# A change to a kernel

A Trainium2 kernel in raw Bass. Each change is traced through the code before it is run; then its result is given, and at the end why.

## The inputs

The reference program's inputs, by name, type and shape:

~~~text
x: float32 [32, 64, 512]
ctx_4096: float32 [32, 64, 512]
L0_xattn_Wq: float32 [64, 64]
L0_xattn_bq: float32 [64]
L0_xattn_Wk: float32 [64, 64]
L0_xattn_bk: float32 [64]
L0_xattn_Wv: float32 [64, 64]
L0_xattn_bv: float32 [64]
L0_xattn_Wo: float32 [64, 64]
L0_xattn_bo: float32 [64]
L0_ffn_W_gate: float32 [512, 8]
L0_ffn_b_gate: float32 [8]
L0_ffn_W_e: float32 [8, 512, 512]
L0_ffn_b_e: float32 [8, 512]
L1_xattn_Wq: float32 [512, 512]
L1_xattn_Wk: float32 [512, 128]
L1_xattn_Wv: float32 [512, 128]
L1_xattn_Wo: float32 [512, 512]
L1_ffn_w_gate: float32 [1376, 512]
L1_ffn_b_gate: float32 [1376]
L1_ffn_w_up: float32 [1376, 512]
L1_ffn_b_up: float32 [1376]
L1_ffn_w_down: float32 [512, 1376]
L1_ffn_b_down: float32 [512]
~~~

## The kernel

This version passes the check below. Parts that the changes do not touch are left out, as marked.

~~~python
import concourse.bass as bass
from concourse import mybir
from collections import namedtuple
from contextlib import ExitStack
F32 = mybir.dt.float32
F32R = mybir.dt.float32r
BF16 = mybir.dt.bfloat16
I32 = mybir.dt.int32
U32 = mybir.dt.uint32
ALU = mybir.AluOpType
ACT = mybir.ActivationFunctionType
AX = mybir.AxisListType
P = 128
BATCH, SEQ, DIM = 32, 64, 512
TILES = BATCH * SEQ // P
KD = DIM // P
# ... lines 17 to 20 left out
EXPERTS = 8
# ... lines 22 to 24 left out
KVH, GROUP, HD = 8, 4, 16
SCALE1 = HD ** -0.5
INTER = 1376
NI = -(-INTER // P)
TG = 4
def after(eng, *counts, tick):
    for n, (sem, value) in enumerate(counts):
# ... lines 32 to 61 left out
    def sb(self, name, shape, dt=F32):
        return self.stack.enter_context(self.nc.sbuf_tensor(self.prefix + name, shape, dt))
    def pb(self, name):
        return self.stack.enter_context(self.nc.psum_tensor(self.prefix + name, [P, 512], F32))
    def sem(self, name):
        self.sems.append(self.stack.enter_context(self.nc.semaphore(self.prefix + name)))
        return self.sems[-1]
# ... lines 69 to 77 left out
                        first = n
def block_diagonal(ap):
    return ap[0:64, 0:64], ap[64:128, 64:128]
KV_EARLY, KV_LATE, KV_COLS, X_RING = 8, 8, P + 16 * (HD + 1), 6
SBUF_END = 229344
def layer0_phase(nc, shared, a):
    shared["layer0"] = a
def expert_phase(nc, shared, b_e):
# ... lines 86 to 94 stand in the diff
    def move_to(self, at):
        self.at = at
    def sb(self, name, shape, dt=F32):
        bytes_each = 4
        for n in shape[1:]:
            bytes_each *= n
        tensor = self.nc.alloc_sbuf_tensor_at(self.prefix + name, shape, dt, offset=self.at)
        self.at += -(-bytes_each // 32) * 32
        return tensor
# ... lines 104 to 115 left out
def first_attention(nc, shared, a, late):
    RING = 8
    GROUPS = tuple((t, 1) for t in range(TILES))
    with ExitStack() as stack:
        c = Ctx(nc, stack, "a_")
        sb, pb, sem = c.sb, c.pb, c.sem
# ... lines 122 to 125 left out
        ident = sb("ident", [P, P])
# ... lines 127 to 142 left out
        before, ones = sb("before", [P, P], BF16), sb("ones", [P, P], BF16)
        k128, below = sb("k128", [P, 8, 16]), sb("below", [P, 8, 8])
        counts, nblk, start, end = sb("counts", [P, 8]), sb("nblk", [P, 8]), sb("start", [P, 8]), sb("end", [P, 8])
# ... lines 146 to 163 left out
        v_made, v_kept, s_made, s_shifted, exp_done = sem("v_made"), sem("v_kept"), sem("s_made"), sem("s_shifted"), sem("exp_done")
# ... lines 165 to 186 left out
        def want(eng, semaphore, value):
            if value > 0:
                eng.wait_ge(semaphore, value)
# ... lines 190 to 193 left out
        def expert_weights(t):
            cols = slice(1024 * (t // 2), 1024 * (t // 2) + 1024)
            return [half[:, cols] for half in ((shared["gu_hi"], shared["gu_lo"]), shared["ex23"])[t % 2]]
        def group_ending(t):
            return next((g for g, (first, n) in enumerate(GROUPS) if first + n - 1 == t), None)
        def groups_until(t):
            return sum(first + n <= t for first, n in GROUPS)
        @block.sync
        def _(sp):
            def load_consts():
                sp.wait_ge(zeroed, 4)
                for buf, w, b, bias, loaded in ((wv, "Wv", bv, "bv", v_consts), (wo, "Wo", bo, "bo", o_consts)):
                    for half, part in enumerate(block_diagonal(buf)):
                        sp.dma_start(part, a[w]).then_inc(loaded, 16)
                        sp.dma_start(b[64 * half:64 * half + 64, :], a[bias].rearrange("(p a) -> p a", a=1)).then_inc(loaded, 16)
# ... lines 209 to 246 left out
            def store_kv(i):
                sp.wait_ge(kv_kept, i + 1)
                sp.dma_start(shared["kv"][i, :, :], kv_stage[i % 2][:, 0:KV_COLS]).then_inc(kv_stored[i % 2], 16)
# ... lines 250 to 279 left out
        def _(pool):
# ... lines 281 to 286 left out
            for buf, pattern, base in ((expert_no, [[1, 8]], 0), (region_at, [[REGION, 8]], P),
                                       (k128, [[0, 8], [P, 16]], 0), (blk, [[1, BLOCKS]], 0)):
                pool.iota(buf[:], pattern, base=base, channel_multiplier=0,
# ... lines 290 to 292 left out
            pool.memset(ident[:, :], 0.0).then_inc(ident0, 1)
# ... lines 294 to 296 left out
            pool.affine_select(out=ident[:, :], in_=ident[:, :], compare_op=ALU.not_equal, fill=1.0,
                               base=0, pattern=[[-1, P]], channel_multiplier=1).then_inc(made_const, 1)
            pool.affine_select(out=before[:, :], in_=before[:, :], compare_op=ALU.is_ge, fill=0.0,
                               base=-1, pattern=[[1, P]], channel_multiplier=-1).then_inc(made_const, 1)
            pool.affine_select(out=below[:, :, :], in_=below[:, :, :], compare_op=ALU.is_ge, fill=0.0,
                               base=-1, pattern=[[1, 8], [-1, 8]], channel_multiplier=0).then_inc(made_const, 1)
            def inverse_deviation(t, m, r, step, done):
                pool.tensor_scalar(m[:, 1:2], m[:, 1:2], EPS, None, ALU.add).then_inc(step, 1)
                pool.wait_ge(step, 2 * t + 1)
                pool.tensor_tensor(r[:, 0:1], m[:, 1:2], minus_half[:, :], ALU.pow).then_inc(step, 1)
                pool.wait_ge(step, 2 * t + 2)
                pool.tensor_scalar(r[:, 1:2], m[:, 0:1], -1.0, r[:, 0:1], ALU.mult, ALU.mult).then_inc(done, 1)
            def scale_x(t):
                pool.wait_ge(mv_ready, t + 1)
                want(pool, xn_ready, t - 1)
                inverse_deviation(t, mv[:, t % 2, :], rstd[:, t % 2, :], rs_step, rs_ready)
            def scale_x1(t):
                pool.wait_ge(mv2_ready, t + 1)
                want(pool, xn2_ready, t - 1)
                inverse_deviation(t, mv2[:, t % 2, :], rstd2[:, t % 2, :], rs2_step, rs2_ready)
# ... lines 317 to 338 left out
        def _(act):
# ... lines 340 to 345 left out
            def keep_v(t):
# ... lines 347 to 350 left out
                act.activation(v[:, t % 2, :, 0:LH], pvy[:, :].rearrange("p (h l) -> p h l", h=H0), ACT.Identity, bias=bv[:, 0:1]).then_inc(v_kept, 1)
            def norm_x(t):
                act.wait_ge(rs_ready, t + 1)
                want(act, q_made, t - 1)
                act.activation(xn[:, t % 2, :], x[t % RING], ACT.Identity, scale=rstd[:, t % 2, 0:1], bias=rstd[:, t % 2, 1:2]).then_inc(xn_ready, 1)
            def norm_x1(t):
# ... lines 357 to 362 left out
                act.activation(xn2[:, t % RING, :], x[t % RING], ACT.Identity, scale=rstd2[:, t % 2, 0:1], bias=rstd2[:, t % 2, 1:2]).then_inc(xn2_ready, 1)
            def exponent(t):
                act.wait_ge(s_shifted, t + 1)
                act.activation(score[:, :], score[:, :], ACT.Exp, scale=SCALE0).then_inc(exp_done, 1)
# ... lines 367 to 416 left out
        def _(pe):
# ... lines 418 to 440 left out
            def make_scores(t):
                pe.wait_ge(q_kept, t + 1)
                pe.wait_ge(k_kept, t + 1)
                want(pe, s_shifted, t)
                for j in range(4):
                    for b in range(2):
                        for r in range(2):
                            rows, cols = slice(64 * r, 64 * r + 64), slice(P * j + 64 * b, P * j + 64 * b + 64)
                            mm = pe.matmul(ps[rows, cols], qT[rows, cols], kT[rows, cols], start=True, stop=True)
                mm.then_inc(s_made, 1)
            def transpose_probs(t):
                pe.wait_ge(exp_done, t + 1)
                want(pe, pt_kept, t)
                for j in range(4):
                    mm = pe.transpose(pt[:, P * j:P * j + P], score[:, P * j:P * j + P], ident[:, :])
                mm.then_inc(pt_made, 1)
            def make_attn(t):
# ... lines 458 to 460 left out
                for h in range(H0):
                    for b in range(2):
                        rows = slice(64 * b, 64 * b + 64)
                        mm = pe.matmul(po[rows, h // 4, 65 * (h % 4):65 * (h % 4) + 65], probT[rows, 64 * h:64 * h + 64],
                                       v[rows, t % 2, h, :], start=True, stop=True)
# ... lines 466 to 475 left out
            def transpose_x(t):
# ... lines 477 to 481 left out
                for j in range(4):
                    mm = pe.transpose(pk[:, P * j:P * j + P], xn2[:, t % RING, P * j:P * j + P], ident[:, :])
# ... lines 484 to 496 left out
            def make_rank(g):
                first, n = GROUPS[g]
# ... lines 499 to 506 left out
            def make_late_k(i):
# ... lines 508 to 512 left out
                elif i == 1:
                    pe.wait_ge(s_shifted, TILES)
                else:
                    pe.wait_ge(kv_kept, i - 1)
                rows = ctx_in[(i + 1) % 3].rearrange("p (k n) -> p k n", k=KD)
                for k in range(KD):
                    pe.matmul(bank[:, 0:P], wk1[:, k, :], rows[:, k, :], start=k == 0, stop=k == KD - 1)
            def make_late_v(i):
                bank, rows = kv_bank(i), ctx_in[(i + 1) % 3].rearrange("p (k n) -> p k n", k=KD)
                for k in range(KD):
                    mm = pe.matmul(bank[:, P:2 * P], rows[:, k, :], wv1[:, k, :], start=k == 0, stop=k == KD - 1)
# ... lines 524 to 561 left out
            pe.wait_ge(seen_ready, len(GROUPS))
            pe.wait_ge(ranked, len(GROUPS))
# ... lines 564 to 569 left out
        def _(dve):
# ... lines 571 to 596 left out
            def shift_scores(t):
# ... lines 598 to 600 left out
                dve.tensor_tensor(score[:, :].rearrange("p (g e) -> p g e", g=8), ps[:, :].rearrange("p (g e) -> p g e", g=8), peak, ALU.subtract).then_inc(s_shifted, 1)
# ... lines 602 to 630 left out
            def mark_experts(g):
                first, n = GROUPS[g]
# ... lines 633 to 636 left out
            def add_marks(g):
                first, n = GROUPS[g]
# ... lines 639 to 641 left out
            def add_region(g):
                n = GROUPS[g][1]
# ... lines 644 to 647 left out
            def pick_ranks(g):
                first, n = GROUPS[g]
# ... lines 650 to 654 left out
            def sum_ranks(g):
                first, n = GROUPS[g]
                dve.wait_ge(picked_ready, g + 1)
                dve.tensor_reduce(at_kept[:, first:first + n, :], picked[:, 0:n, :, :], AX.X, ALU.add).then_inc(summed_ready, 1)
            def round_ranks(g):
                first, n = GROUPS[g]
# ... lines 661 to 723 left out
            def spread(ap, rows):
                return ap.rearrange("p (x e) -> p x e", x=1).to_broadcast([P, rows, 8])
# ... lines 726 to 736 left out
            then(dve.tensor_tensor(end[:, :], start[:, :], nblk[:, :], ALU.add))
            step(dve.tensor_tensor(change[:, :], row0[:, 1:9], row0[:, 0:8], ALU.subtract))
            then(dve.tensor_scalar(shared["last"][:, :], end[:, 7:8], -1.0, None, ALU.add))
            step(dve.tensor_tensor(change[:, :], change[:, :], n128[:, :], ALU.subtract))
            then(dve.tensor_scalar(blk[:, :], blk[:, :], shared["last"][:, 0:1], None, ALU.min))
            then(dve.tensor_tensor(passed[:, :, :], each(blk[:, :], 8), spread(end[:, :], BLOCKS), ALU.is_ge))
# ... lines 743 to 754 left out
def identity(pool, buf, zeroed, made):
    pool.memset(buf[:, :], 0.0).then_inc(zeroed, 1)
    pool.wait_ge(zeroed, 1)
    pool.affine_select(out=buf[:, :], in_=buf[:, :], compare_op=ALU.not_equal, fill=1.0,
                       base=0, pattern=[[-1, P]], channel_multiplier=1).then_inc(made, 1)
def experts(nc, shared, b_e, late):
    RING = 4
    with ExitStack() as stack:
        c = Ctx(nc, stack, "b_")
        sb, pb, sem = c.sb, c.pb, c.sem
        bias, ident = sb("bias", [P, EXPERTS * DIM]), sb("ident", [P, P])
        rows, biased, result = sb("rows", [P, RING, DIM]), sb("biased", [P, 2, DIM]), sb("result", [P, 3, DIM])
        rowsT_hi, rowsT_lo = sb("rowsT_hi", [P, 2, DIM], F32R), sb("rowsT_lo", [P, 2, DIM], F32R)
        pt, py = [pb(f"pt{i}") for i in range(2)], [pb(f"py{i}") for i in range(2)]
# ... lines 769 to 772 left out
        table, halves = shared["table"], ((shared["gu_hi"], shared["gu_lo"]), shared["ex23"])
# ... lines 774 to 776 left out
        def want(eng, semaphore, value):
            if value > 0:
                eng.wait_ge(semaphore, value)
        @block.sync
        def _(sp):
            def load(b):
                row = sp.value_load(table[0:1, 0, b:b + 1], min_val=0, max_val=EXPERTS * REGION - P)
                want(sp, t_made, b - RING + 1)
                sp.dma_start(rows[:, b % RING, :], shared["xs"][bass.ds(row, P), :]).then_inc(rows_loaded[b % RING], 16)
# ... lines 786 to 796 left out
            for b in range(BLOCKS + 6):
                if b < BLOCKS:
                    load(b)
                if b == 3:
                    sp.dma_start(bias[:, :], b_e.rearrange("e h -> (e h)").partition_broadcast(P)).then_inc(bias_loaded, 16)
# ... lines 802 to 808 left out
        def _(pool):
            identity(pool, ident, zeroed, ident_made)
        @block.tensor
        def _(pe):
            pe.wait_ge(ident_made, 1)
            def transpose_rows(b):
                pe.wait_ge(rows_loaded[b % RING], 16 * (b // RING + 1))
                want(pe, lo_kept, b - 1)
                for k in range(KD):
                    mm = pe.transpose(pt[b % 2][:, P * k:P * k + P], rows[:, b % RING, P * k:P * k + P], ident[:, :])
# ... lines 819 to 841 left out
        def _(act):
# ... lines 843 to 846 left out
            def rectify(b):
                act.wait_ge(biased_made, b + 1)
                want(act, stored[b % 3], 16 * (b // 3))
                act.activation(result[:, b % 3, :], biased[:, b % 2, :], ACT.Relu, scale=0.5).then_inc(result_made, 1)
# ... lines 851 to 856 left out
        def _(dve):
# ... lines 858 to 861 left out
            def add_bias(b):
# ... lines 863 to 867 left out
                dve.tensor_tensor(biased[:, b % 2, :], py[b % 2][:, :], bias[:, bass.ds(at, DIM)], ALU.add).then_inc(biased_made, 1)
# ... lines 869 to 873 left out
def feed_forward(nc, c, shared, a, out, given):
    TOK, GROUPS, LAST = TG * P, TILES // TG, NI - 1
    STEPS = GROUPS * NI
    TURN = {2: 0, 4: 1, 6: 2, 8: 3}
    sem, place = c.sem, Placed(nc, "d_", given.base)
    nT_hi, nT_lo = place.sb("nT_hi", [P, 2, KD, TOK], F32R), place.sb("nT_lo", [P, 2, KD, TOK], F32R)
    place.move_to(given.base + C_PLACES["y_in"] + 8 * DIM)
    hid_hi, hid = place.sb("hid_hi", [P, 2, TOK], F32R), place.sb("hid", [P, 2, TOK])
    hid_lo = place.sb("hid_lo", [P, 2, TOK], F32R)
    place.move_to(given.base + C_PLACES["kv"])
    down_hi, down_lo = place.sb("down_hi", [P, NI, DIM], F32R), place.sb("down_lo", [P, NI, DIM], F32R)
    place.move_to(max(place.at, given.base + C_PLACES["end"]))
    stage, silu = place.sb("stage", [P, 2, DIM]), place.sb("silu", [P, 2, TOK])
    b_gate, b_up, b_down = place.sb("b_gate", [P, NI]), place.sb("b_up", [P, NI]), place.sb("b_down", [P, DIM])
    ident, n_in, x_res = given.ident, given.rows, given.residuals
    pgate, pup, pdown = given.four_banks[0:2], given.four_banks[2:4], given.down_banks
    names = ("bias_loaded down_hi_made down_lo_made t_made nhi_kept nlo_kept gate_made up_made "
             "silu_made hid_made hi_made lo_made high_used down_done bank_done res_biased y_ready")
# ... lines 892 to 897 stand in the diff
    def width(i):
        return min(P, INTER - P * i)
    def bank_of(t):
        return (pgate[0], pgate[1], pup[0], pup[1])[t] if t < TG else pgate[turn_step(t) % 2]
    def turn_step(t):
        return NI * (t // TG - 1) + 2 + 2 * (t % TG)
    def load_first(sp):
        for t in range(TG):
            if t == 0:
                sp.wait_ge(given.n_stored, 16 * TG)
            sp.dma_start(n_in[:, t, :], shared["n3"][t, :, :]).then_inc(first_loaded[t], 16)
        for buf, b in ((b_gate, "b_gate"), (b_up, "b_up")):
            sp.dma_start(buf[:, 0:LAST], a[b + "_main"]).then_inc(bias_loaded, 16)
            sp.dma_start(buf[0:width(LAST), LAST:NI], a[b + "_rest"]).then_inc(bias_loaded, 16)
        sp.dma_start(b_down[:, :], a["b_down"].partition_broadcast(P)).then_inc(bias_loaded, 16)
        for i in range(2):
            sp.dma_start(stage[0:width(i), i, :], a["w_down"][P * i:P * i + width(i), :]).then_inc(down_loaded[i], 16)
# ... lines 915 to 927 stand in the diff
            sp.dma_start(stage[0:width(i), i % 2, :], a["w_down"][P * i:P * i + width(i), :]).then_inc(down_loaded[i % 2], 16)
        def store(t):
            sp.wait_ge(y_ready, t + 1)
            sp.dma_start(out_v[t, :, :], x_res[t % TG]).then_inc(stored[t % TG], 16)
        load_n(4)
# ... lines 933 to 939 stand in the diff
                load_n(6 + (i == 7))
        for g in range(GROUPS):
            if 0 < g < GROUPS - 1:
                for n in range(TG):
                    load_n(TG * (g + 1) + n)
            if g:
                for n in range(TG):
# ... lines 947 to 949 left out
        for n in range(TG):
            store(TG * (GROUPS - 1) + n)
        for n in range(TG):
            sp.wait_ge(stored[n], 16 * GROUPS)
    def gpsimd(pool):
# ... lines 955 to 957 left out
            pool.tensor_tensor(down_lo[0:w, i, :], stage[0:w, i % 2, :], down_hi[0:w, i, :].bitcast(F32), ALU.subtract).then_inc(down_lo_made, 1)
        def add_bias(t):
            if t == 0:
                pool.wait_ge(bias_loaded, 80)
            pool.wait_ge(res_loaded[t % TG], 16 * (t // TG) + 16)
            pool.tensor_tensor(x_res[t % TG], x_res[t % TG], b_down[:, :], ALU.add).then_inc(res_biased, 1)
        for i in range(NI):
# ... lines 965 to 970 stand in the diff
        if g >= 2 and n == 0:
            act.wait_ge(up_made, NI * (g - 1))
        act.activation(nT_hi[:, g % 2, :, P * n:P * n + P], bank_of(t)[:, :].rearrange("p (k n) -> p k n", k=KD), ACT.Copy).then_inc(nhi_kept, 1)
    def keep_first_high(act):
        for t in range(TG):
            keep_high_n(act, t)
    def scalar(act):
        act.wait_ge(bias_loaded, 80)
        def high_down(i):
            w = width(i)
            if i == 0:
                act.wait_ge(given.w_made, TILES)
            act.wait_ge(down_loaded[i % 2], 16 * (i // 2 + 1))
            act.activation(down_hi[0:w, i, :], stage[0:w, i % 2, :], ACT.Copy).then_inc(down_hi_made, 1)
        def gate(s):
# ... lines 986 to 990 left out
            act.activation(silu[0:w, s % 2, :], pgate[s % 2][0:w, :], ACT.Silu, bias=b_gate[0:w, i:i + 1]).then_inc(silu_made, 1)
# ... lines 992 to 995 left out
            act.wait_ge(hid_made, s + 1)
            act.activation(hid_hi[0:w, s % 2, :], hid[0:w, s % 2, :], ACT.Copy).then_inc(hi_made, 1)
        for s in range(STEPS):
            g, i = s // NI, s % NI
            gate(s)
            if g == 0:
                high_down(i)
# ... lines 1003 to 1013 stand in the diff
        mm.then_inc(t_made, 1)
    def transpose_first(pe):
        for t in range(TG):
            transpose_n(pe, t)
    def product(pe, s, which, bank, made):
        g, i = s // NI, s % NI
        w = width(i)
        if g == 0:
            if i == 0:
                pe.wait_ge(given.gu_lo, TILES - 1)
            elif i == 5:
                pe.wait_ge(given.gu_lo, TILES)
        for k in range(KD):
# ... lines 1027 to 1029 left out
            mm = pe.matmul(bank[0:w, :], gu_lo[:, cols], nT_hi[:, g % 2, k, :], start=False, stop=k == KD - 1)
# ... lines 1031 to 1042 left out
    def tensor(pe):
# ... lines 1044 to 1047 left out
        def down(s):
# ... lines 1049 to 1053 left out
            if s == 0:
                pe.wait_ge(given.x3_ready, TILES)
# ... lines 1056 to 1068 left out
        for s in range(STEPS):
# ... lines 1070 to 1074 left out
            if s % NI in TURN and s // NI + 1 < GROUPS:
                transpose_n(pe, TG * (s // NI + 1) + TURN[s % NI])
# ... lines 1077 to 1083 left out
    def vector(dve):
# ... lines 1085 to 1095 left out
        def keep_low(s):
# ... lines 1097 to 1099 left out
            elif s == 0:
                dve.wait_ge(given.gu_lo, TILES)
# ... lines 1102 to 1111 left out
        for s in range(STEPS):
# ... lines 1113 to 1115 left out
            if i in TURN and g + 1 < GROUPS:
                keep_low_n(dve, TG * (g + 1) + TURN[i])
            if i == 0 and g:
                finish(g - 1)
        finish(GROUPS - 1)
    return FeedForward(load_first, sync, gpsimd, keep_first_high, scalar, transpose_first, make_first_gate, tensor, keep_low_n, vector)
def second_attention(nc, shared, a, late, ffn_args, out):
    EARLY, RING = KV_EARLY, X_RING + 2
    GUC = 2 * KD * INTER // TILES
    with ExitStack() as stack:
        c = Ctx(nc, stack, "c_")
        base = SBUF_END - X_RING * 4 * DIM - nc.sbuf_bytes_remaining
        sb, pb, sem = Placed(nc, "c_", base).sb, c.pb, c.sem
        proj_hi, proj_lo = sb("proj_hi", [P, 2, KD * DIM], F32R), sb("proj_lo", [P, 2, KD * DIM], F32R)
        wk, wv, ctxT = late.wk, late.wv, late.ctxT
        ident, minus_half, own_head = sb("ident", [P, P]), sb("minus_half", [P, 1]), sb("own_head", [P, 2])
# ... lines 1132 to 1138 stand in the diff
        q_rows, qT, attn, attnT = (sb(n, [P, DIM]) for n in ("q_rows", "qT", "attn", "attnT"))
        xT_hi, xT_lo, aT_hi, aT_lo = (sb(n, [P, DIM], F32R) for n in ("xT_hi", "xT_lo", "aT_hi", "aT_lo"))
        score, probT = sb("score", [P, 2, 1024]), sb("probT", [P, 2, DIM])
        x_more = sb("x_more", [P, RING - X_RING, DIM])
        x = [late.x[:, i, :] for i in range(X_RING)] + [x_more[:, i, :] for i in range(RING - X_RING)]
        ps = stack.enter_context(nc.psum_tensor("c_ps", [P, 4, 512], F32))
        po = pb("po")
        b0, b1, b2 = (pb(f"bank{i}") for i in range(3))
        names = ("zeroed const_made proj_hi_made proj_lo_made gu_hi gu_lo x2_added x2_ready stat_step mv_ready rs_step "
                 "rs_ready xn_ready xt_made xhi_kept xlo_kept q_made q_kept kv_made kt_kept v_kept keys_ready s_made max_step "
                 "q_rows_kept qt_made s_shifted exp_done pt_made pt_kept o_made sum_step o_kept a_turned ahi_kept alo_kept w_made x3_ready")
        (zeroed, const_made, proj_hi_made, proj_lo_made, gu_hi, gu_lo, x2_added, x2_ready, stat_step, mv_ready, rs_step,
         rs_ready, xn_ready, xt_made, xhi_kept, xlo_kept, q_made, q_kept, kv_made, kt_kept, v_kept, keys_ready, s_made, max_step,
         q_rows_kept, qt_made, s_shifted, exp_done, pt_made, pt_kept, o_made, sum_step, o_kept, a_turned, ahi_kept, alo_kept, w_made, x3_ready,
         ) = (sem(n) for n in names.split())
        stat3_step, mv3_ready, rs3_step, rs3_ready, n_ready, n_stored = (sem(n) for n in ("stat3_step", "mv3_ready", "rs3_step", "rs3_ready", "n_ready", "n_stored"))
        proj_loaded = [sem(f"proj_loaded{i}") for i in range(4)]
        gu_loaded, x3_stored = ([sem(f"{n}{i}") for i in range(2)] for n in ("gu_loaded", "x3_stored"))
        x1_loaded, kv_loaded = ([sem(f"{n}{i}") for i in range(4)] for n in ("x1_loaded", "kv_loaded"))
        y_loaded, values_zeroed = [sem(f"y_loaded{i}") for i in range(2)], sem("values_zeroed")
# ... lines 1159 to 1165 stand in the diff
        wo_v = a["Wo"].rearrange("(k p) n -> p k n", p=P)
        def full(t):
            return 16 * (t // 2 + 1)
        def full4(t):
            return 16 * (t // 4 + 1)
        def want(eng, semaphore, value):
            if value > 0:
                eng.wait_ge(semaphore, value)
# ... lines 1174 to 1177 left out
        def keys_of(t):
            return kv[:, t % EARLY, 0:P]
        def values_of(t):
            return kv[:, t % EARLY, P:KV_COLS].rearrange("p (b j r d) -> p b j r d", b=2, j=4, r=2)
        def probs_bank(b, g):
            return ((b1, b0), (b2, b1))[b][g]
        @block.sync
        def _(sp):
            def load_weights(n):
                if n == 3:
                    sp.wait_ge(proj_lo_made, 3)
                src = (wq_v, wo_v)[n // 2][:, 2 * (n % 2):2 * (n % 2) + 2, :]
                sp.dma_start(weight_stage(n).rearrange("p (k n) -> p k n", k=2), src).then_inc(proj_loaded[n], 16)
            def load_x1(t):
# ... lines 1192 to 1198 stand in the diff
                sp.wait_ge(o_made, 4 * (t - EARLY) + 4)
                sp.dma_start(kv[:, t % EARLY, :], shared["kv"][t - EARLY, :, :]).then_inc(kv_loaded[t % 4], 16)
            def load_gate_up(t):
                want(sp, gu_lo, t - 1)
                if t < 2:
                    sp.wait_ge(proj_lo_made, 4)
                sp.dma_start(stage[:, t % 2, :], a["gate_up"][t, :, :]).then_inc(gu_loaded[t % 2], 16)
            def store_x3(t):
                sp.wait_ge(x3_ready, t + 1)
                sp.dma_start(shared["x3"][t, :, :], x[t % RING]).then_inc(x3_stored[t % 2], 16)
            def store_norm(t):
                sp.wait_ge(n_ready, t + 1)
                sp.dma_start(shared["n3"][t, :, :], n_out[:, :]).then_inc(n_stored, 16)
# ... lines 1212 to 1217 left out
            for m in range(-1, TILES + 2):
                if RING <= m + 5 < TILES:
                    load_x1(m + 5)
                if EARLY <= m + EARLY - 2 < TILES:
                    load_kv(m + EARLY - 2)
                if 0 <= m - 1 and m + 1 < TILES:
                    load_gate_up(m + 1)
                if m == TILES - 2:
                    sp.wait_ge(x2_ready, TILES)
# ... lines 1227 to 1232 stand in the diff
        def _(pool):
            def make_constants():
                pool.memset(minus_half[:, :], -0.5).then_inc(const_made, 1)
                pool.memset(ident[:, :], 0.0).then_inc(zeroed, 1)
                pool.memset(head8[:, :], 1.0).then_inc(zeroed, 1)
                pool.wait_ge(zeroed, 2)
                pool.affine_select(out=ident[:, :], in_=ident[:, :], compare_op=ALU.not_equal, fill=1.0,
                                   base=0, pattern=[[-1, P]], channel_multiplier=1).then_inc(const_made, 1)
                pool.affine_select(out=head8[:, :], in_=head8[:, :], compare_op=ALU.is_ge, fill=0.0,
                                   base=0, pattern=[[-HD, 8]], channel_multiplier=1).then_inc(zeroed, 1)
                pool.wait_ge(zeroed, 3)
                pool.affine_select(out=head8[:, :], in_=head8[:, :], compare_op=ALU.is_ge, fill=0.0,
                                   base=HD - 1, pattern=[[HD, 8]], channel_multiplier=-1).then_inc(zeroed, 1)
# ... lines 1246 to 1250 left out
            def gather(t):
                want(pool, x2_ready, t - 1)
                for k in range(2):
                    pool.indirect_dma_start(out=y_in[:, 2 * (t % 2) + k, :], out_offset=None, in_=shared["ys"],
                                            in_offset=bass.IndirectOffsetOnAxis(ap=shared["y_at"][:, 2 * t + k:2 * t + k + 1], axis=0)).then_inc(y_loaded[t % 2], 16)
            def add_rows(t):
# ... lines 1257 to 1261 left out
                pool.tensor_tensor(x[t % RING], x[t % RING], y_in[:, 2 * (t % 2), :], ALU.add).then_inc(x2_added, 1)
                pool.wait_ge(x2_added, t + 1)
                pool.tensor_tensor(x[t % RING], x[t % RING], y_in[:, 2 * (t % 2) + 1, :], ALU.add).then_inc(x2_ready, 1)
            def inverse_deviation(t, m, r, step, done):
                pool.tensor_scalar(m[:, 1:2], m[:, 1:2], EPS, None, ALU.add).then_inc(step, 1)
                pool.wait_ge(step, 2 * t + 1)
                pool.tensor_tensor(r[:, 0:1], m[:, 1:2], minus_half[:, :], ALU.pow).then_inc(step, 1)
                pool.wait_ge(step, 2 * t + 2)
                pool.tensor_scalar(r[:, 1:2], m[:, 0:1], -1.0, r[:, 0:1], ALU.mult, ALU.mult).then_inc(done, 1)
            def scale_x2(t):
                pool.wait_ge(mv_ready, t + 1)
                want(pool, xn_ready, t - 1)
# ... lines 1274 to 1281 stand in the diff
                else:
                    pool.wait_ge(kv_loaded[t % 4], 16 * ((t - EARLY) // 4 + 1))
                want(pool, s_made, 2 * t - 2)
                for b in range(2):
                    ins = pool.tensor_tensor(keys[:, t % 2, b, :].rearrange("p (h e) -> p h e", h=2),
                                             keys_of(t)[:, 64 * b:64 * b + 64].rearrange("p (x e) -> p x e", x=1).to_broadcast([P, 2, 64]),
                                             own_head[:, :].rearrange("p (h x) -> p h x", x=1).to_broadcast([P, 2, 64]), ALU.mult)
                    ins.then_inc(keys_ready, 1)
            def low_part(t):
                pool.wait_ge(gu_hi, t + 1)
                dst = slice(GUC * t, GUC * t + GUC)
                pool.tensor_tensor(shared["gu_lo"][:, dst], stage[:, t % 2, :], shared["gu_hi"][:, dst].bitcast(F32), ALU.subtract).then_inc(gu_lo, 1)
# ... lines 1294 to 1320 left out
            ffn.gpsimd(pool)
        @block.scalar
        def _(act):
            def high_weights(n):
                act.wait_ge(proj_loaded[n], 16)
                act.activation(proj_hi[:, n // 2, 1024 * (n % 2):1024 * (n % 2) + 1024], weight_stage(n), ACT.Copy).then_inc(proj_hi_made, 1)
            def keep_kT(t):
                act.wait_ge(kv_made, t + 1)
                act.activation(keys_of(t), kv_bank(t)[:, 0:P], ACT.Copy).then_inc(kt_kept, 1)
            def norm_x(t):
                act.wait_ge(rs_ready, t + 1)
                want(act, xt_made, t - 1)
                act.activation(xn[:, t % 2, :], x[t % RING], ACT.Identity, scale=rstd[:, t % 2, 0:1], bias=rstd[:, t % 2, 1:2]).then_inc(xn_ready, 1)
# ... lines 1334 to 1340 stand in the diff
                act.activation(xT_hi[:, :], b0[:, :], ACT.Copy).then_inc(xhi_kept, 1)
            def keep_q_rows(t):
                act.wait_ge(q_made, t + 1)
                want(act, qt_made, t)
                act.activation(q_rows[:, :], b2[:, :], ACT.Copy).then_inc(q_rows_kept, 1)
            def keep_q(t):
                act.wait_ge(qt_made, t + 1)
                want(act, s_made, 2 * t)
                act.activation(qT[:, :].rearrange("p (b g q) -> p g b q", b=2, g=GROUP),
                               b1[:, :].rearrange("p (g b q) -> p g b q", g=GROUP, b=2), ACT.Copy).then_inc(q_kept, 1)
            def exponent(t, b):
                act.wait_ge(s_shifted, 2 * t + b + 1)
                act.activation(score[:, b, :], score[:, b, :], ACT.Exp, scale=SCALE1).then_inc(exp_done, 1)
# ... lines 1354 to 1358 left out
            def keep_high_attn(t):
                act.wait_ge(a_turned, 2 * t + 2)
                want(act, w_made, t)
# ... lines 1362 to 1369 left out
            high_weights(1)
            for t in (3, 4, 5):
                keep_kT(t)
            norm_x(0)
            keep_high_x(0)
            keep_kT(6)
            keep_q_rows(0)
            norm_x(1)
# ... lines 1378 to 1385 stand in the diff
                    exponent(m, 0)
                if m == 0:
                    high_weights(2)
                if m + 1 < TILES:
                    keep_q_rows(m + 1)
                if m < TILES:
                    keep_probT(m, 0, 0)
                    keep_probT(m, 0, 1)
                if 0 <= m - 1 < TILES:
                    keep_high_attn(m - 1)
                if m + 1 < TILES:
                    keep_q(m + 1)
                if m + 2 < TILES:
# ... lines 1399 to 1411 stand in the diff
            ffn.scalar(act)
        @block.tensor
        def _(pe):
            def make_kv(t):
                pe.wait_ge(late.ctx_loaded[t], 16)
                if t == 0:
                    pe.wait_ge(late.weights_loaded, 32)
                if t in (5, 6, 7):
# ... lines 1420 to 1422 left out
                rows = ctxT[t].rearrange("p (k n) -> p k n", k=KD)
                for k in range(KD):
                    pe.matmul(bank[:, 0:P], wk[:, k, :], rows[:, k, :], start=k == 0, stop=k == KD - 1)
                for k in range(KD):
                    mm = pe.matmul(bank[:, P:2 * P], rows[:, k, :], wv[:, k, :], start=k == 0, stop=k == KD - 1)
                mm.then_inc(kv_made, 1)
            def transpose_x(t):
# ... lines 1430 to 1434 left out
                elif t:
                    pe.wait_ge(x3_ready, t - 2)
                for k in range(KD):
                    mm = pe.transpose(b0[:, P * k:P * k + P], xn[:, t % 2, P * k:P * k + P], ident[:, :])
                mm.then_inc(xt_made, 1)
            def product(bank, which, hi, lo, low_ready, value):
                for k in range(KD):
                    rows, cols = slice(P * k, P * k + P), slice(DIM * k, DIM * k + DIM)
                    pe.matmul(bank[:, :], hi[:, rows], proj_hi[:, which, cols], start=k == 0, stop=False)
                    pe.matmul(bank[:, :], hi[:, rows], proj_lo[:, which, cols], start=False, stop=False)
                pe.wait_ge(low_ready, value)
                for k in range(KD):
                    rows, cols = slice(P * k, P * k + P), slice(DIM * k, DIM * k + DIM)
                    mm = pe.matmul(bank[:, :], lo[:, rows], proj_hi[:, which, cols], start=False, stop=k == KD - 1)
# ... lines 1449 to 1458 left out
            def transpose_q(t):
                pe.wait_ge(q_rows_kept, t + 1)
                want(pe, pt_kept, 4 * t - 3)
                for g in range(GROUP):
                    mm = pe.transpose(b1[:, P * g:P * g + P], q_rows[:, P * g:P * g + P], ident[:, :])
                mm.then_inc(qt_made, 1)
            def scores(t, b):
                pe.wait_ge(q_kept, t + 1)
                pe.wait_ge(keys_ready, 2 * t + b + 1)
                want(pe, s_shifted, 2 * t + b)
# ... lines 1469 to 1471 left out
                for g in range(2):
                    for r in range(4):
                        rows, cols = slice(32 * r, 32 * r + 32), slice(256 * b + P * g, 256 * b + P * g + P)
                        mm = pe.matmul(ps[:, r, P * g:P * g + P], qT[rows, cols], keys[rows, t % 2, b, :], start=True, stop=True)
                mm.then_inc(s_made, 1)
            def transpose_probs(t, b, g):
# ... lines 1478 to 1487 left out
                elif g:
                    if t + 1 < TILES:
                        pe.wait_ge(xlo_kept, t + 2)
                    else:
                        pe.wait_ge(x3_ready, t - 1)
# ... lines 1493 to 1496 left out
                for j in range(4):
                    at = 256 * j + P * g
                    mm = pe.transpose(probs_bank(b, g)[:, P * j:P * j + P], score[:, b, at:at + P], ident[:, :])
                mm.then_inc(pt_made, 1)
            def attend(t, b, g):
# ... lines 1502 to 1510 left out
                for q in range(4):
                    for j in range(4):
                        at = 34 * (4 * g + q)
                        mm = pe.matmul(po[32 * j:32 * j + 32, at:at + 34], probT[:, g, P * j + 32 * q:P * j + 32 * q + 32],
                                       kv[:, t % EARLY, P + 136 * b + 34 * j:P + 136 * b + 34 * j + 34], start=True, stop=True)
                mm.then_inc(o_made, 1)
            def project(t):
# ... lines 1518 to 1521 left out
                else:
                    pe.wait_ge(x3_ready, t)
                pe.wait_ge(ahi_kept, t + 1)
                product(b0, 1, aT_hi, aT_lo, alo_kept, t + 1).then_inc(w_made, 1)
# ... lines 1526 to 1533 left out
            for m in range(TILES + 1):
# ... lines 1535 to 1543 left out
                if m < TILES:
                    scores(m, 1)
                    transpose_probs(m, 0, 0)
                    transpose_probs(m, 0, 1)
                if m + 1 < TILES:
                    transpose_q(m + 1)
                if m < TILES:
                    attend(m, 0, 0)
# ... lines 1552 to 1564 stand in the diff
            def low_weights(n):
                dve.wait_ge(proj_hi_made, n + 1)
                cols = slice(1024 * (n % 2), 1024 * (n % 2) + 1024)
                dve.tensor_tensor(proj_lo[:, n // 2, cols], weight_stage(n), proj_hi[:, n // 2, cols].bitcast(F32), ALU.subtract).then_inc(proj_lo_made, 1)
            def sum_x2(t):
                dve.wait_ge(x2_ready, t + 1)
                dve.bn_stats(stats[:, t % 2, :], x[t % RING]).then_inc(stat_step, 1)
            def average_x2(t):
# ... lines 1573 to 1593 left out
            def shift_scores(t, b):
# ... lines 1595 to 1598 left out
                dve.tensor_tensor(score[:, b, :].rearrange("p (r g e) -> p r g e", r=4, e=64), all_scores(), peak, ALU.subtract).then_inc(s_shifted, 1)
# ... lines 1600 to 1614 left out
            def keep_low_attn(t):
                dve.wait_ge(ahi_kept, t + 1)
                want(dve, w_made, t)
                dve.tensor_tensor(aT_lo[:, :], attnT[:, :], aT_hi[:, :].bitcast(F32), ALU.subtract).then_inc(alo_kept, 1)
            def add_attn(t):
                dve.wait_ge(w_made, t + 1)
                dve.tensor_tensor(x[t % RING], b0[:, :], x[t % RING], ALU.add).then_inc(x3_ready, 1)
            def sum_x3(t):
                dve.wait_ge(x3_ready, t + 1)
                dve.bn_stats(stats3[:, t % 2, :], x[t % RING]).then_inc(stat3_step, 1)
            def average_x3(t):
                dve.wait_ge(stat3_step, t + 1)
                want(dve, rs3_ready, t - 1)
                dve.bn_aggr(mv3[:, t % 2, :], stats3[:, t % 2, :]).then_inc(mv3_ready, 1)
            dve.memset(kv[:, :, P:KV_COLS], 0.0).then_inc(values_zeroed, 1)
            dve.wait_ge(values_zeroed, 1)
            for r in range(2):
                dve.memset(kv[64 * r:64 * r + 64, :, P:KV_COLS].rearrange("p s (n r d) -> p s n r d", r=2, d=HD + 1)[:, :, :, r, HD:HD + 1], 1.0).then_inc(values_zeroed, 1)
# ... lines 1633 to 1647 left out
            for m in range(TILES + 2):
                if 0 <= m - 2 < TILES:
                    add_attn(m - 2)
                if m < TILES:
                    max_scores(m, 0)
                    shift_scores(m, 0)
                if m + 1 < TILES:
                    keep_low_x(m + 1)
                if m == 0:
# ... lines 1657 to 1665 stand in the diff
                if 0 <= m - 2 < TILES:
                    sum_x3(m - 2)
                if 0 <= m - 1 < TILES:
                    turn_attn(m - 1, 1)
                if 0 <= m - 2 < TILES:
                    average_x3(m - 2)
                if m < TILES:
                    max_scores(m, 1)
# ... lines 1674 to 1682 stand in the diff
                    invert_sums(m, 0)
                    keep_attn(m, 0)
                if m + 3 < TILES:
                    sum_x2(m + 3)
                if m < TILES:
# ... lines 1688 to 1693 stand in the diff
    gu_lo_at = SBUF_END - nc.sbuf_bytes_remaining - 4 * whole
    shared["gu_ends"] = [nc.alloc_sbuf_tensor_at(n, [P, whole - filled], F32, offset=at + 4 * filled)
                         for n, at in (("gu_hi_end", gu_lo_at - 4 * whole), ("gu_lo_end", gu_lo_at))]
    shared["kv"] = nc.dram_tensor("late_keys_values", [KV_LATE, P, KV_COLS], F32, kind="Internal").ap()
    with ExitStack() as stack:
        with ExitStack() as moe:
            shared["ex23"] = [moe.enter_context(nc.sbuf_tensor(f"expert_{n}", [P, 2 * EXPERTS * DIM], F32R)) for n in ("hi23", "lo23")]
            first_attention(nc, shared, shared["layer0"], shared["layer1"])
# ... lines 1702 to 1704 left out
def build(nc, a, out, phases=4):
    with ExitStack() as stack:
        def sb(name, shape, dt=F32):
            return stack.enter_context(nc.sbuf_tensor(name, shape, dt))
        def dram(name, shape):
            return nc.dram_tensor(name, shape, F32, kind="Internal").ap()
        shared = {
            "xs": dram("expert_rows", [EXPERTS * REGION, DIM]), "ys": dram("expert_results", [BLOCKS * P, DIM]),
            "x1": dram("x_after_attention0", [TILES, P, DIM]), "x3": dram("x_after_attention1", [TILES, P, DIM]),
            "n3": dram("norm_after_attention1", [TILES, P, DIM]),
            "last": sb("last", [P, 1]), "table": sb("table", [P, 2, BLOCKS], I32), "y_at": sb("y_at", [P, 2 * TILES], I32),
        }
        shared["x2"] = dram("x_after_experts", [TILES, P, DIM])
        with ExitStack() as moe:
            shared["w_hi"] = moe.enter_context(nc.sbuf_tensor("expert_w_hi", [P, EXPERTS * EW], F32R))
            shared["w_lo"] = moe.enter_context(nc.sbuf_tensor("expert_w_lo", [P, EXPERTS * EW], F32R))
# ... lines 1721 to 1730 left out
        shared["gu_lo"] = sb("gate_up_lo", [P, 2 * KD * INTER], F32R)
# ... lines 1732 to 1738 left out
def layout(inputs):
# ... lines 1740 to 1747 left out
    for b in ("gate", "up"):
        bias, full = a.pop("L1_ffn_b_" + b), INTER // P
        a[f"b_{b}_main"] = bias[:full * P].reshape(full, P).T
        a[f"b_{b}_rest"] = bias[full * P:].reshape(-1, 1)
# ... lines 1752 to 1763 left out
~~~

## The check

Each version is built for the chip and then run in the instruction-level simulator with its race detector on. The run must end, and the outputs must be finite and agree with the reference within bounds. A version can fail by a data race, a semaphore race, a deadlock, NaN or inf, wrong values, a read of memory that it has not written, or a refusal by the build. The simulator fills memory that was never written with NaN and refuses most reads of bytes that still belong to an earlier tile. The race detector takes semaphore waits and drains, with what follows from them, as order. Queue order serves between TensorE's matmuls and transposes, except in the row-tile case below; on another engine it does not order a compute instruction's write after an earlier compute instruction's read, whatever the distance. It also counts as data races, when nothing orders them, two engines on one PSUM bank and 32-partition quadrant, reads included; two matmuls from different row tiles of one tiling mode into one bank and quadrant; and two Pool instructions in which different Q7 cores both read or both write the same 16 partitions, the cores being counted from each operand's start partition. A wait on an engine's compute instruction covers its earlier compute instructions. Most reads of SBUF or PSUM bytes last written under another tensor's name are refused, padding included.

## Change 1, to the kernel above

~~~diff
--- before.py
+++ after.py
@@ -86,9 +86,9 @@
     shared["b_e"] = b_e
 def layer1_phase(nc, shared, a):
     shared["layer1"] = a
-Handover = namedtuple("Handover", "base ident rows residuals four_banks down_banks w_made x3_ready gu_lo x3_stored n_stored n_ready")
+Handover = namedtuple("Handover", "base ident rows residuals four_banks down_banks w_made x3_ready gu_lo x3_stored n_stored stat3_step rs3_ready rstd3")
 FeedForward = namedtuple("FeedForward", "load_first sync gpsimd keep_first_high scalar transpose_first make_first_gate tensor keep_first_low vector")
-C_PLACES = {"y_in": 35936, "kv": 53728, "end": 101344}
+C_PLACES = {"y_in": 36032, "kv": 53824, "end": 101440}
 class Placed:
     def __init__(self, nc, prefix, at):
         self.nc, self.prefix, self.at = nc, prefix, at
@@ -892,6 +892,7 @@
     (bias_loaded, down_hi_made, down_lo_made, t_made, nhi_kept, nlo_kept, gate_made, up_made,
      silu_made, hid_made, hi_made, lo_made, high_used, down_done, bank_done, res_biased, y_ready) = (sem("ffn_" + n) for n in names.split())
     res_loaded, stored, first_loaded = ([sem(f"ffn_{n}{i}") for i in range(TG)] for n in ("res_loaded", "stored", "first_loaded"))
+    n_scaled = sem("ffn_n_scaled")
     n_loaded, down_loaded = ([sem(f"ffn_{n}{i}") for i in range(2)] for n in ("n_loaded", "down_loaded"))
     out_v = out.rearrange("(t b) s d -> t (b s) d", b=2)
     gu_hi, gu_lo = shared["gu_hi"], shared["gu_lo"]
@@ -915,13 +916,14 @@
     def sync(sp):
         def load_n(t):
             sp.wait_ge(t_made, t - 1)
-            sp.dma_start(n_in[:, t % 2, :], shared["n3"][t, :, :]).then_inc(n_loaded[t % 2], 16)
+            sp.wait_ge(given.x3_stored[t % 2], 16 * (t // 2 + 1))
+            sp.dma_start(n_in[:, t % 2, :], shared["x3"][t, :, :]).then_inc(n_loaded[t % 2], 16)
         def load_residual(g, n):
             if g:
                 sp.wait_ge(stored[n], 16 * g)
             else:
                 sp.wait_ge(given.x3_stored[n % 2], 8 * TILES)
-                sp.wait_ge(given.n_ready, TILES)
+                sp.wait_ge(given.stat3_step, TILES)
             sp.dma_start(x_res[n], shared["x3"][TG * g + n, :, :]).then_inc(res_loaded[n], 16)
         def load_down(i):
             sp.wait_ge(down_lo_made, i - 1)
@@ -933,7 +935,6 @@
         load_n(5)
         for n in range(TG):
             load_residual(0, n)
-        sp.wait_ge(given.n_stored, 16 * TILES)
         for i in range(2, NI):
             load_down(i)
             if i in (5, 7):
@@ -965,6 +966,11 @@
             low_down(i)
         for t in range(TILES):
             add_bias(t)
+    def scale_n(act, t):
+        if t == TG:
+            act.wait_ge(given.rs3_ready, TILES)
+        act.wait_ge(n_loaded[t % 2], 16 * ((t - TG) // 2 + 1))
+        act.activation(n_in[:, t % 2, :], n_in[:, t % 2, :], ACT.Identity, scale=given.rstd3[:, t, 0:1], bias=given.rstd3[:, t, 1:2]).then_inc(n_scaled, 1)
     def keep_high_n(act, t):
         act.wait_ge(t_made, t + 1)
         n, g = t % TG, t // TG
@@ -1003,11 +1009,13 @@
             keep_high(s)
             if i in TURN and g + 1 < GROUPS:
                 keep_high_n(act, TG * (g + 1) + TURN[i])
+            if i + 1 in TURN and g + 1 < GROUPS:
+                scale_n(act, TG * (g + 1) + TURN[i + 1])
     def transpose_n(pe, t):
         if t < TG:
             pe.wait_ge(first_loaded[t], 16)
         else:
-            pe.wait_ge(n_loaded[t % 2], 16 * ((t - TG) // 2 + 1))
+            pe.wait_ge(n_scaled, t - TG + 1)
             pe.wait_ge(silu_made, turn_step(t) + 1)
         for k in range(KD):
             mm = pe.transpose(bank_of(t)[:, P * k:P * k + P], n_in[:, t if t < TG else t % 2, P * k:P * k + P], ident[:, :])
@@ -1132,7 +1140,7 @@
         head8 = sb("head8", [P, 8])
         smax, rsum = sb("smax", [P, 2, 16]), sb("rsum", [P, 2, 16, 1])
         stats, mv, rstd = sb("stats", [P, 2, 6]), sb("mv", [P, 2, 2]), sb("rstd", [P, 2, 2])
-        stats3, mv3, rstd3 = sb("stats3", [P, 2, 6]), sb("mv3", [P, 2, 2]), sb("rstd3", [P, 2, 2])
+        stats3, mv3, rstd3 = sb("stats3", [P, 2, 6]), sb("mv3", [P, 2, 2]), sb("rstd3", [P, TILES, 2])
         n_out = sb("n_out", [P, DIM])
         y_in, xn, stage = sb("y_in", [P, 4, DIM]), sb("xn", [P, 2, DIM]), sb("stage", [P, 2, GUC])
         kv, keys = sb("kv", [P, EARLY, KV_COLS]), sb("keys", [P, 2, 2, P])
@@ -1159,7 +1167,7 @@
         N_CONST = 3
         ffn = feed_forward(nc, c, shared, ffn_args, out, Handover(
             base, ident, y_in, x[0:TG], [ps[:, r, :] for r in range(4)], [po, b0, b1, b2],
-            w_made, x3_ready, gu_lo, x3_stored, n_stored, n_ready))
+            w_made, x3_ready, gu_lo, x3_stored, n_stored, stat3_step, rs3_ready, rstd3))
         stack.callback(c.clear)
         block = stack.enter_context(nc.Block())
         wq_v = a["Wq"].rearrange("(k p) n -> p k n", p=P)
@@ -1192,7 +1200,10 @@
                 if t >= RING:
                     sp.wait_ge(x2_ready, t - 3)
                     sp.wait_ge(x3_stored[(t - RING) % 2], full(t - RING))
-                    sp.wait_ge(n_ready, t - RING + 1)
+                    if t - RING < TG:
+                        sp.wait_ge(n_ready, t - RING + 1)
+                    else:
+                        sp.wait_ge(stat3_step, t - RING + 1)
                 sp.dma_start(x[t % RING], shared["x1"][t, :, :]).then_inc(x1_loaded[t % 4], 16)
             def load_kv(t):
                 sp.wait_ge(keys_ready, 2 * (t - EARLY) + 2)
@@ -1227,6 +1238,7 @@
                     ffn.load_first(sp)
                 if 0 <= m - 2 < TILES:
                     store_x3(m - 2)
+                if 0 <= m - 2 < TG:
                     store_norm(m - 2)
             ffn.sync(sp)
         @block.gpsimd
@@ -1274,8 +1286,7 @@
                 inverse_deviation(t, mv[:, t % 2, :], rstd[:, t % 2, :], rs_step, rs_ready)
             def scale_x3(t):
                 pool.wait_ge(mv3_ready, t + 1)
-                want(pool, n_ready, t - 1)
-                inverse_deviation(t, mv3[:, t % 2, :], rstd3[:, t % 2, :], rs3_step, rs3_ready)
+                inverse_deviation(t, mv3[:, t % 2, :], rstd3[:, t, :], rs3_step, rs3_ready)
             def spread_keys(t):
                 if t < EARLY:
                     pool.wait_ge(kt_kept, t + 1)
@@ -1334,7 +1345,7 @@
             def norm_x3(t):
                 act.wait_ge(rs3_ready, t + 1)
                 want(act, n_stored, 16 * t)
-                act.activation(n_out[:, :], x[t % RING], ACT.Identity, scale=rstd3[:, t % 2, 0:1], bias=rstd3[:, t % 2, 1:2]).then_inc(n_ready, 1)
+                act.activation(n_out[:, :], x[t % RING], ACT.Identity, scale=rstd3[:, t, 0:1], bias=rstd3[:, t, 1:2]).then_inc(n_ready, 1)
             def keep_high_x(t):
                 act.wait_ge(xt_made, t + 1)
                 want(act, q_made, t)
@@ -1378,8 +1389,6 @@
             keep_kT(7)
             keep_q(0)
             for m in range(TILES + 2):
-                if m == TILES:
-                    ffn.keep_first_high(act)
                 if m + 1 < TILES:
                     keep_high_x(m + 1)
                 if m < TILES:
@@ -1399,13 +1408,15 @@
                     norm_x(m + 2)
                 if m < TILES:
                     exponent(m, 1)
+                    if m == TILES - 1:
+                        ffn.keep_first_high(act)
                     if m == 0:
                         high_weights(3)
                     else:
                         high_part(m - 1)
                     keep_probT(m, 1, 0)
                     keep_probT(m, 1, 1)
-                if 0 <= m - 2 < TILES:
+                if 0 <= m - 2 < TG:
                     norm_x3(m - 2)
                 if m == TILES:
                     high_part(m - 1)
@@ -1552,13 +1563,14 @@
                     attend(m, 0, 1)
                 if m == TILES:
                     ffn.make_first_gate(pe)
+                if m == TILES - 1:
+                    pe.wait_ge(s_shifted, 2 * TILES)
+                    ffn.transpose_first(pe)
                 if 0 <= m - 1 < TILES:
                     project(m - 1)
                 if m < TILES:
                     transpose_probs(m, 1, 0)
                     transpose_probs(m, 1, 1)
-                if m == TILES - 1:
-                    ffn.transpose_first(pe)
             ffn.tensor(pe)
         @block.vector
         def _(dve):
@@ -1657,9 +1669,6 @@
                     low_weights(2)
                     sum_x2(2)
                     average_x2(2)
-                if m == TILES:
-                    ffn.keep_first_low(dve, 0)
-                    ffn.keep_first_low(dve, 1)
                 if 0 <= m - 1 < TILES:
                     invert_sums(m - 1, 1)
                     keep_attn(m - 1, 1)
@@ -1674,9 +1683,6 @@
                     shift_scores(m, 1)
                 if m == 0:
                     low_weights(3)
-                if m == TILES:
-                    ffn.keep_first_low(dve, 2)
-                    ffn.keep_first_low(dve, 3)
                 if 0 <= m - 1 < TILES:
                     keep_low_attn(m - 1)
                 if m < TILES:
@@ -1688,6 +1694,9 @@
                     turn_attn(m, 0)
                 if m + 3 < TILES:
                     average_x2(m + 3)
+                if m == TILES - 1:
+                    for n in range(TG):
+                        ffn.keep_first_low(dve, n)
             ffn.vector(dve)
 def ffn_phase(nc, shared, a, out):
     filled, whole = 2 * EXPERTS * DIM, 2 * KD * INTER
~~~

### Trace

1. The hunks in order.
 - Handover loses `n_ready` and gains `stat3_step rs3_ready rstd3`; the three C_PLACES offsets grow by 96.
 - New semaphore `n_scaled`.
 - `load_n` reads `shared["x3"]` after a wait on `x3_stored`; `load_residual(0, n)` waits `stat3_step`; the wait for `n_stored` 256 goes.
 - New `scale_n` on ScalarE, in place on `n_in` slot t % 2; calls at i = 1, 3, 5, 7.
 - `transpose_n` waits `n_scaled`.
 - `rstd3` becomes [P, 16, 2]; Handover arguments follow.
 - `load_x1` waits `n_ready` or `stat3_step`; `store_norm` and `norm_x3` run for tiles 0 to 3 only.
 - `scale_x3` loses its `n_ready` wait.
 - `keep_first_high` and `keep_first_low` move into m = 15, and `transpose_first` moves earlier within it, with a PE wait on `s_shifted` 32.

2. Offsets in bytes. `proj_hi` and `proj_lo` take 32768; `ident` 512, then `minus_half`, `own_head`, `head8` 96 give 33376. `smax`, `rsum` add 256, `stats` 64, `mv` and `rstd` 64, `stats3` 64, `mv3` 32: 33856. `rstd3` is 16*2*4 = 128: 33984. `n_out` 2048: 36032, the new `y_in`. Then 8192 + 4096 + 5504 gives 53824, the new `kv`. Then 12800 + 2048 + 8192 + 8192 + 8192 + 4096 + 4096 gives 101440, the new `end`. All three agree. The FFN tail ends at base + 111808; base rests on unprinted allocations, so the total cannot be formed. Growth is 96 bytes.

3. Does anything overlay `rstd3` (33856 to 33984) before `scale_n` reads it? `nT_hi` and `nT_lo` end at 32768, and `hid_hi` starts at 36032 + 4096. No overlay. Its writers are `inverse_deviation` calls with `rstd3[:, t, :]`, and `act.wait_ge(given.rs3_ready, TILES)` at t = 4 covers all 16. Dropping `want(pool, n_ready, t - 1)` is harmless, since each tile has its own row. `mv3` keeps two slots, guarded by `want(dve, rs3_ready, t - 1)`.

4. `load_x1(t)`, t = 8..15. For t = 8..11 the wait is `n_ready` 1..4, and `norm_x3` makes exactly 4. For t = 12..15 the wait is `stat3_step` 5..8. Readers of x[t % 8] for tile 4..7 are the store (`x3_stored` wait), `bn_stats` (this wait) and earlier readers that precede `x3_ready`. `norm_x3` no longer reads those tiles. SP at m = 10 needs `stat3_step` 8, produced by DVE at m = 9. No cycle.

5. `norm_x3(t)` waits `n_stored` 16*t up to 48, and `store_norm` makes 64. `load_first` needs 64 at m = 14; those stores are issued at m = 2..5. No printed wait now asks for more than 4 `n_ready` or 64 `n_stored`.

6. `load_n(4)` waits `x3_stored[0]` ≥ 48 when 8 stores of that parity have been issued. Can later stores fill the count? The Trainium skill's DMA page warns of DMAs that share a semaphore. Here `load_x1(14)` already waited `x3_stored[0]` 64 and `load_x1(15)` waited `x3_stored[1]` 64. At that point, m = 9 and 10, SP had issued stores only through tile m - 3 = 6 and 7, so 64 was every increment issued. Hence 48, 48, 64, 64 for tiles 4..7 are already met by the right stores. For t = 8 the wait is 80, but `load_residual(0, 0)` and `(0, 1)` waited 128 on both first. No ambiguous wait.

7. Slots of `n_in`. `load_n(4)` overwrites slot 0 after `t_made` 3, past the transpose of tile 0. `load_n(6)` waits `t_made` 5: transpose 4 waited `n_scaled` 1, which follows ScalarE's `n_loaded[0]` 16. So the increment towards 32 cannot meet the wait for 16. Middle trip: tile 10 waits `n_loaded[0]` 64; `load_n(10)` needs `t_made` 9, PE step 13, and the scale is at ACT step 16. Last: tile 15 waits `n_loaded[1]` 96, and `load_n(15)` needs `t_made` 14, PE step 26 + ... corrected next.

8. Tile 13 is the fourteenth transpose, at PE step 22 + 4 = 26; `scale_n(15)` runs at ACT step 22 + 7 = 29. It is behind nothing that needs it. Transpose 15 is PE step 30 and waits `n_scaled` 12, the twelfth scale. Counts agree.

9. Does the earlier wait on ScalarE lock group 0? `scale_n(4)` at ACT step 1 needs `rs3_ready` 16, which comes from `add_attn(15)`, `sum_x3(15)` and `average_x3(15)`, all before `ffn.vector`, and from PE's `project(15)` before `ffn.tensor`. `scale_n(6)` at step 5 needs `load_n(6)`, behind `load_down(5)`, which needs `down_lo_made` 4, from `high_down(3)` at ACT step 3. `scale_n(7)` at step 7 needs `down_lo_made` 6, from `high_down(5)`, and `t_made` 6, from PE step 4. Both producers come first.

10. In-place ACTIVATE on SBUF with [P,1] scale and bias is a legal form. It gives x * rstd - mean * rstd, as `norm_x3` does. `n_in` is `y_in` under its own name, and `hid_hi` covers only rows 2 and 3, so slots 0 and 1 keep that name.

11. Moved transposes write `ps` banks 0..3. Could DVE still read scores? `pe.wait_ge(s_shifted, 2 * TILES)` follows `shift_scores(15, 1)`, the last reader, and also puts the 32-row score matmuls behind it. DVE reaches that shift needing `s_made` 32 (issued earlier on PE) and work of tile 14 whose printed producers are also earlier.

12. `nT_hi[:, 0]` lies on bytes 0..8191, which is `proj_hi[:, 0]`, the query weights; `project` uses `proj_hi[:, 1]`. Are query products finished? ScalarE's `keep_q_rows(15)` at m = 14 waited `q_made` 16. DVE's `nT_lo[:, 0]` lies on `proj_lo[:, 0]`; its wait stands in an unprinted body. `nT[:, 1]` is written only after `high_down(0)` waited `w_made` 16.

13. Cycle check at m = 15. PE: `attend(15, 0, 1)`, shift wait, first transposes, `project(14)`, `transpose_probs(15, 1, 0)`. ACT does `keep_probT(15, 0, *)` and `keep_high_attn(14)` before `keep_first_high`, so PE has those. `project(14)` needs `alo_kept` 15, from `keep_low_attn(14)`, which DVE issues before `keep_first_low`. `keep_probT(15, 1, 0)` follows `keep_first_high` and needs only PE. `high_part(14)` stays ahead of the first gate's `gu_lo` 15. No cycle.

14. Removed waits. `down_lo[10]` covers 96832..98880, over `x_more` from 97344, the slot of tile 14. Its store and `bn_stats` reads must finish first. SP's `load_residual(0, *)` waits `x3_stored` 128 and `stat3_step` 16 before `load_down(2)`, and Pool's write follows those loads. Residual loads into x[0:4] are covered by the same waits. `sum_x3(t)` rewriting a `stats3` slot follows its wait on DVE's own `add_attn(t)`, later than `average_x3(t - 2)`.

15. Weighing. No fault was found. The riskiest new access is the `x3` read in `load_n`, closed for tiles 4 to 7 by `sp.wait_ge(x3_stored[(t - RING) % 2], full(t - RING))` and later by the 128 waits. Next is the early write of `nT_hi` over `proj_hi`, closed by `act.wait_ge(q_made, t + 1)`. What stays open is the unprinted `keep_low_n` and `make_first_gate` bodies. The forecast is that this version passes.

Verdict before the run: it passes the check (chance of passing: 86 in 100).

### Result

The version passed the check. It also gave the right result on a Trainium2 chip.

## Why change 1 passed

A near version failed with a data race:

~~~text
RaceCondition: Single-core race (core 0)
READ(c_x_more_7156) without proper synchronization with prior op WRITE(d_stage_7164) that updates c_ffn_down_loaded0 to 16, but this READ only waited on c_ffn_down_loaded0 >= 0 since its last clear or decrement (16 increments before that are not counted). The prior op is SDMA packets on HWDGE queue of SP (qSPDynamicHW) engines 0,1,2,3,4,5,6,7,8,9,10,11,12,13,14,15 (#250 on engine 0).
[cut]
~~~

From that version to this one:

~~~diff
--- before.py
+++ after.py
@@ -89,5 +89,5 @@
 Handover = namedtuple("Handover", "base ident rows residuals four_banks down_banks w_made x3_ready gu_lo x3_stored n_stored stat3_step rs3_ready rstd3")
 FeedForward = namedtuple("FeedForward", "load_first sync gpsimd keep_first_high scalar transpose_first make_first_gate tensor keep_first_low vector")
-C_PLACES = {"y_in": 35936, "kv": 53728, "end": 101344}
+C_PLACES = {"y_in": 36032, "kv": 53824, "end": 101440}
 class Placed:
     def __init__(self, nc, prefix, at):
~~~

The easiest place to break was the hand-kept byte map. `rstd3` as `[P, TILES, 2]` takes 128 bytes where the two-row form took 32, so everything placed after it moves up by 96. `x_more` now runs from base + 97344 to base + 101440. `C_PLACES = {"y_in": 36032, "kv": 53824, "end": 101440}` moves the feed-forward overlay with it: `place.move_to(max(place.at, given.base + C_PLACES["end"]))` puts its `stage` exactly where `x_more` ends, since `down_lo` ends earlier, at 98880.

With the old `"end": 101344` of the near version, `stage` slot 0 starts 96 bytes inside `x_more`. Those bytes are the last 24 fp32 columns of `x[7]`, the slot of tile 15. `load_first` issues the `w_down` load for i = 0 at m = 14, counted by `down_loaded[0]`, while tile 15 is still in use. The message names this pair of tensors and this semaphore: a READ of `c_x_more` against the DMA WRITE of `d_stage`. The reading instruction is not named; it is likely one of tile 15's late reads, such as `add_attn(15)` or `sum_x3(15)`. The deciding rule comes from the message and the check: a read of bytes that a DMA wrote must be ordered after that write by semaphore waits or drains, with what follows from them, for instance by a wait on that DMA's semaphore. Here separate addresses remove the need.

The trace in hindsight. The forecast was right. Step 2 decided it: it added the layout up in bytes and found 36032, 53824 and 101440 to agree with the new constants; the recount gives the same. It did not say what a stale `end` would hit, and step 15 ranked the `x3` read in `load_n` as riskiest instead, which the near version's failure does not bear out. Step 2 left the SBUF total open and step 12 left the wait in `keep_low_n` open, since those lines are not printed; step 15 adds `make_first_gate`. The pass settles these for the checker, and the chip run gave the right result.

To carry over. When a tensor grows ahead of others in a region that a second phase overlays by hand-written offsets, add up the layout again and compare every offset constant, above all the end mark behind which the next phase loads early by DMA.
